# Graph attention with residual and layer normalisation, sparse path with dense fallback

A Trainium2 kernel in raw Bass, and a series of changes to it. Each change is traced through the code, then its result is given.

The first loops run in four turns: PE projects thirty-two node tiles into keys and values, ACT copies them to `row`, SP stores them in `kv_table`, and PE and DVE pack adjacency rows into keys and decode up to sixteen neighbours per node. Nodes are then sorted by degree into places (`places`, `find_places`, `write_order`, `lists`), in two halves of sixteen tiles. In the main loop the Pool queue gathers each tile's `x` rows and neighbour rows into `xq` and a 25-slot `arena`; DVE scores, softens and weighs them, PE sums and projects, and ACT copies, joins and normalises before Pool scatters the rows to `out`. Counting semaphores such as `kv_in`, `weighted`, `pv_ps`, `y_ps` and `near_ok` order the engines, and the placement plan `ROOM` says which tile's `pv_ps` frees a slot range. A flag counts breaches of the sparse limits and selects a dense path under `If(crowded > 0)`.

## The inputs

The reference program's inputs, by name, type and shape:

~~~text
x: float32 [4096, 256]
adj: float32 [4096, 4096]
L0_gnn_Wks: float32 [8, 256, 64]
L0_gnn_Wqs: float32 [8, 256, 64]
L0_gnn_Wvs: float32 [8, 256, 64]
L0_gnn_Wo: float32 [8, 64, 256]
~~~

## The kernel

This version passes the check below. Parts that the changes do not touch are left out, as marked.

~~~python
import numpy as np
import concourse.bass as bass
from concourse import mybir
from contextlib import ExitStack
def graph_attention_resnorm_kernel(nc, x, adj, wks, wqs, wvs, wo, out):
    fp32 = mybir.dt.float32
    bf16 = mybir.dt.bfloat16
    i32 = mybir.dt.int32
    u32 = mybir.dt.uint32
    ALU = mybir.AluOpType
    ACT = mybir.ActivationFunctionType
    AX = mybir.AxisListType
    P = 128
    N, D = x.shape
    H, _, KD = wks.shape
    HK = H * KD
    T = N // P
    DC = D // P
    HC = HK // P
    EPS = 1e-5
    BIG = 1e16
    SCALE = float(KD) ** -0.5
    BANK = 512
    NB = N // BANK
    DIGITS = N // BANK
    KEY = BANK
    SEGS = 4
    SEG = BANK // SEGS
    LEVELS = 3
    BIAS = 127 * KEY
    NEAR = 16
    CAND = LEVELS * SEGS * 8
    GT = 16
    G = T // GT
    CAPS = [12, 5, 5, 4, 4, 4, 3, 3, 3, 3, 2, 2, 2, 2, 2, 1]
    LIMITS = [(0, 1, 12), (1, 3, 5), (3, 6, 4), (6, 10, 3), (10, 15, 2), (15, 16, 1)]
    ORDER = [15, 12, 7, 13, 3, 10, 2, 9, 11, 0, 14, 5, 4, 8, 1, 6] + [GT + i for i in (2, 11, 12, 8, 4, 3, 10, 13, 1, 7, 5, 6, 14, 9, 15, 0)]
    CAP = [CAPS[i % GT] for i in ORDER]
    SLOTS = 25
    def rooms():
        user = [-1] * SLOTS
        plan = []
        for t, c in enumerate(CAP):
            a = min(range(SLOTS - c + 1), key=lambda a: (max(user[a:a + c]), a))
            plan.append((a, max(user[a:a + c]) + 1))
            user[a:a + c] = [t] * c
        return plan
    ROOM = rooms()
    PIECE = 6
    WEIGHED = 3
    TURNS, TILES, SCANS, BATCH = 4, 8, 6, 3
    EARLY = TURNS * SCANS + 1
    BATCHES = [(a, min(BATCH, T - a)) for a in range(0, T, BATCH)]
    STEPS = 4 + 4 * LEVELS + 1 + 3 * BATCH + 3
    NBAD = 2 * len(BATCHES) + G * len(LIMITS)
    RING = 8
    SIDES = 4
    RESULTS = 6
    X_AHEAD = 2
    LAG = 7
    LATE_FROM = 1
    SORT_AT = 9
    ORDER_AT = 10
    ORDER_PARTS = 2
    LISTS_AT = 12
    HALF = N // 2
    kv = nc.dram_tensor("kv_table", (N, 2 * HK), fp32, kind="Internal").ap()
    order = nc.dram_tensor("order_table", (N, 1 + NEAR), i32, kind="Internal").ap()
    ctx = ExitStack()
    with ctx:
        def sb(name, shape, dt=fp32):
            return ctx.enter_context(nc.sbuf_tensor(name, shape, dt))
        def sem(name):
            return ctx.enter_context(nc.semaphore(name))
# ... lines 75 to 135 left out
        def carve(shape):
            n = int(np.prod(shape[1:]))
            v = spare[0:shape[0], taken[0]:taken[0] + n]
            taken[0] += n
            return v.rearrange("p (a c) -> p a c", c=shape[2]) if len(shape) == 3 else v
# ... lines 141 to 158 left out
        banks = [ctx.enter_context(nc.psum_tensor(f"bank{i}", [P, BANK], fp32)) for i in range(8)]
        PACK, XT, KV = 0, 2, 4
        XQ_PS, OT_PS, Q_PS, O_PS, Y_PS = 2, 3, 4, 6, 7
# ... lines 162 to 269 left out
        adj_t = adj.rearrange("(t p) m -> t p m", p=P)
        adj_v = adj.rearrange("(t p) (h m) -> t h p m", p=P, h=2)
        kv_v = kv.rearrange("(t p) c -> t p c", p=P)
        order_g = order.rearrange("(g i p) c -> g p i c", i=GT, p=P)
        kv_h = kv.rearrange("(t p) (g k) -> p t g k", p=P, k=KD)
        kv_b = kv.rearrange("(b t p) (g k) -> b p t g k", p=P, t=4, k=KD)
        out_t = out.rearrange("(t p) d -> t p d", p=P)
        def gathered(t):
            return arena[:, ROOM[t][0]:ROOM[t][0] + CAP[t], :]
        def weighings(t):
            return sum(-(-CAP[i] // WEIGHED) for i in range(t))
        def late_tile(v):
            return EARLY + v - LATE_FROM if 0 <= v - LATE_FROM < T - EARLY else None
        def scanned(e):
            return 3 * (e // 4) + e % 4 if e % 4 < 3 else None
        def every_turn(eng, turn, between):
            turn(0, first=True)
            with eng.Fori(1, TURNS - 1) as i:
                turn(i)
            between()
            turn(TURNS - 1, last=True)
        @block.sync
        def _(sp):
            for n in range(2):
                sp.dma_start(row[:, n, 2 * HK:], x_v[n, :, :]).then_inc(x_in[n], 16)
            for c in range(DC):
                for j, wsrc in enumerate((wks, wvs)):
# ... lines 297 to 301 left out
            def load_adj(t, b, first=False):
                if not first:
                    sp.wait_ge(adj_used, t - 1)
                sp.dma_start(adj_sb[:, b, :, :].rearrange("p h m -> p (h m)"), adj_t[t, :, :]).then_inc(adj_in[b], 16)
            def store(n, b):
                sp.wait_ge(kv_copied, n * 2 + 2)
                sp.sem_inc(passed_sp, 1)
                sp.dma_start(kv_v[n, :, :], row[:, b, 0:2 * HK]).then_inc(rows_out[b], 16)
            def turn(i, first=False, last=False):
                for e in range(TILES):
                    n = i * TILES + e
                    if not (last and e >= TILES - 2):
                        b = (e + 2) % 4
                        if not (first and e < 2):
                            sp.wait_ge(xT_ps, n - 1)
                            sp.sem_inc(passed_sp, 1)
                        sp.dma_start(row[:, b, 2 * HK:], x_v[n + 2, :, :]).then_inc(x_in[b], 16)
                    j = scanned(e)
                    if j is not None:
                        load_adj(i * SCANS + j + 1, (j + 1) % 2, first=(first and j == 0))
                    if not (first and e < 2):
                        store(n - 2, (e - 2) % 4)
            def read_order(g):
                sp.wait_ge(order_out, (g + 1) * (16 * GT))
                sp.dma_start(srt[:, g * GT:(g + 1) * GT, :], order_g[g, :, :, :]).then_inc(order_in, 16)
            def other_weights():
                for c in range(DC):
                    sp.dma_start(w[:, c, 2 * HK:].rearrange("p (h k) -> p h k", h=H),
                                 wqs[:, c * P:(c + 1) * P, :].rearrange("h p k -> p h k")).then_inc(wq_in, 16)
                sp.dma_start(wo_sb[:], wo.rearrange("h k o -> (h k) o").rearrange("(c p) o -> p c o", p=P)).then_inc(wo_in, 16)
            every_turn(sp, turn, other_weights)
            for n in (T - 2, T - 1):
                store(n, n % 4)
            read_order(0)
            for t in range(TURNS * SCANS + 1, T):
                if t == EARLY + 1:
                    sp.wait_ge(kv_in[LATE_FROM], 16 * CAP[LATE_FROM])
                load_adj(t, t % 2)
            read_order(1)
            sp.wait_ge(flag_ok, 1)
            crowded = sp.value_load(flag[0:1, 0:1], min_val=0, max_val=1 << 20)
            sp.wait_ge(sparse_done, 1)
            with sp.If(crowded > 0):
                sp.dma_start(res[:], x.rearrange("(t p) d -> p t d", p=P)).then_inc(g_res_in, 16)
                with sp.Fori(0, H) as h:
                    sp.wait_ge(g_head_done, h * T + 1)
                    sp.dma_start(vh[:], kv_h[:, :, H + h, :]).then_inc(g_head_in, 16)
                    sp.dma_start(woh[:], wo[h, :, :]).then_inc(g_head_in, 16)
                    sp.dma_start(wqh[:], wqs[h, :, :].rearrange("(c p) k -> p c k", p=P)).then_inc(g_head_in, 16)
                    with sp.Fori(0, NB) as b:
                        sp.wait_ge(g_kT_ps, h * NB + b + 1)
# ... lines 353 to 363 left out
        def _(pool):
# ... lines 365 to 373 left out
            nc.gpsimd.memset(ones[:], 1.0).then_inc(sort_consts, 1)
            nc.gpsimd.iota(degrees[:], [[-1, NEAR], [0, GT]], base=NEAR, channel_multiplier=0,
                           allow_small_or_imprecise_dtypes=True).then_inc(sort_consts, 1)
            nc.gpsimd.iota(nodes[:], [[P, T]], base=0, channel_multiplier=1).then_inc(sort_consts, 1)
            pool.wait_ge(before_zero, 1)
            nc.gpsimd.affine_select(out=before[:], in_=before[:], compare_op=ALU.is_gt, fill=-1.0, base=0,
                                    pattern=[[1, P]], channel_multiplier=-1).then_inc(sort_consts, 1)
            nc.gpsimd.memset(arena[:], 0.0).then_inc(arena_zero, 1)
            pool.wait_ge(arena_zero, 1)
            def write_order(g, part=0, parts=1):
                pool.wait_ge(rank_ok, g + 1)
                for i in range(g * GT + part * GT // parts, g * GT + (part + 1) * GT // parts):
                    nc.gpsimd.indirect_dma_start(order[:, :], bass.IndirectOffsetOnAxis(ap=rank[:, i:i + 1], axis=0),
                                                 rec[:, i, :], None).then_inc(order_out, 16)
            write_order(0)
            for b in range(4):
                pool.wait_ge(rows_out[b], 16 * (T // 4))
            def fetch_x(t):
                place = ORDER[t]
                pool.wait_ge(near_ok, t // GT + 1)
                if t >= RING:
                    pool.wait_ge(y_ps, t - RING + 1)
                nc.gpsimd.indirect_dma_start(xq[:, t % RING, :], None, x[:, :],
                                             bass.IndirectOffsetOnAxis(ap=near[:, place, 0:1], axis=0)).then_inc(xq_in[t % RING], 16)
            def fetch(t):
                place = ORDER[t]
                if ROOM[t][1]:
                    pool.wait_ge(pv_ps, ROOM[t][1])
                for a in range(CAP[t]):
                    nc.gpsimd.indirect_dma_start(gathered(t)[:, a, :], None, kv[:, :],
                                                 bass.IndirectOffsetOnAxis(ap=near[:, place, 1 + a:2 + a], axis=0),
                                                 bounds_check=N - 1, oob_is_err=False).then_inc(kv_in[t % RING], 16)
            def give(t):
                pool.wait_ge(normed, t + 1)
                nc.gpsimd.indirect_dma_start(out[:, :], bass.IndirectOffsetOnAxis(ap=near[:, ORDER[t], 0:1], axis=0),
                                             joined_sb[:, t % RESULTS, :], None).then_inc(given[t % RESULTS], 16)
            for t in range(X_AHEAD):
                fetch_x(t)
            for t in range(T + LAG):
                if t + X_AHEAD < T:
                    fetch_x(t + X_AHEAD)
                if t < T:
                    fetch(t)
                if 0 <= t - ORDER_AT < ORDER_PARTS:
                    write_order(1, t - ORDER_AT, ORDER_PARTS)
                if t >= LAG:
                    give(t - LAG)
            for b in range(RESULTS):
                pool.wait_ge(given[b], 16 * len(range(b, T, RESULTS)))
            pool.sem_inc(sparse_done, 1)
        @block.tensor
        def _(pe):
            pe.wait_ge(ident_ok, 1)
            pe.wait_ge(digits_ok, 2 + DIGITS)
            pe.wait_ge(w_in, 16 * 2 * DC)
            def pack(t, b, first=False):
                pe.wait_ge(diag_ok, t + 1)
                if not first:
                    pe.wait_ge(keys_ok, t - 1)
                packed_ps = banks[PACK + b][:]
                halves = adj_sb[:, b, :, :].rearrange("p h m -> p (h m)").bitcast(bf16).rearrange("p (m two) -> p m two", two=2)
                for k in range(DIGITS):
                    last = nc.tensor.matmul(packed_ps, digit[:, k, :], halves[:, k * BANK:(k + 1) * BANK, 1],
                                            start=(k == 0), stop=False)
                last.then_inc(adj_used, 1)
                nc.tensor.matmul(packed_ps, ones2[:], column[:], start=False, stop=True).then_inc(packed, 1)
# ... lines 440 to 453 left out
            def places(g):
                flat = onehot[:].rearrange("p d t -> p (d t)")
                pe.wait_ge(onehot_ok, g + 1)
                nc.tensor.matmul(banks[PACK][:, 0:NEAR * GT], ones[:], flat, start=True, stop=True)
                nc.tensor.matmul(banks[PACK][:, NEAR * GT:2 * NEAR * GT], before[:], flat, start=True,
                                 stop=True).then_inc(place_ps, 1)
            def turn(i, first=False, last=False):
                for e in range(TILES):
                    project(i * TILES + e, e % 4, i * (TILES // 4) + e // 4 + 1, first=(first and e < 2))
# ... lines 463 to 469 left out
                    if last and e == 3:
                        pe.wait_ge(keys_ok, i * SCANS + 3)
                        places(0)
            pe.wait_ge(sort_consts, 4)
            every_turn(pe, turn, lambda: None)
            def turned(t):
                pe.wait_ge(xq_in[t % RING], (t // RING + 1) * 16)
                for c in range(DC):
                    last = nc.tensor.transpose(banks[XQ_PS][:, c * P:(c + 1) * P], xq[:, t % RING, c * P:(c + 1) * P], ident[:])
                last.then_inc(xqT_ps, 1)
            def query(t):
                if t >= 2:
                    pe.wait_ge(shifted, t - 1)
                pe.wait_ge(xqT_ok, t + 1)
                for c in range(DC):
                    last = nc.tensor.matmul(banks[Q_PS + t % 2][:], xT[:, 0, c, :], w[:, c, 2 * HK:],
                                            start=(c == 0), stop=(c == DC - 1))
                last.then_inc(q_ps, 1)
            def accumulate(t):
                v = gathered(t)
                done = weighings(t)
                for a in range(CAP[t]):
                    if a % WEIGHED == 0:
                        done += 1
                        pe.wait_ge(weighted, done)
                    last = nc.tensor.matmul(banks[O_PS][:], ident[:], v[:, a, HK:], start=(a == 0), stop=(a == CAP[t] - 1))
                last.then_inc(pv_ps, 1)
            def turn_sum(t):
                pe.wait_ge(o_copied, t + 1)
                for k in range(HC):
                    last = nc.tensor.transpose(banks[OT_PS][:, k * P:(k + 1) * P], o_sb[:, k * P:(k + 1) * P], ident[:])
                last.then_inc(oT_ps, 1)
            def project_sum(t):
                if t:
                    pe.wait_ge(joined, t)
                nc.tensor.matmul(banks[Y_PS][:, 0:D], ident[:], xq[:, t % RING, :], start=True, stop=False)
                pe.wait_ge(oT_copied, t + 1)
                for k in range(HC):
                    last = nc.tensor.matmul(banks[Y_PS][:, 0:D], oT_sb[:, k, :], wo_sb[:, k, :],
                                            start=False, stop=(k == HC - 1))
                last.then_inc(y_ps, 1)
            for t in range(TURNS * SCANS, EARLY):
                pack(t, t % 2)
            pe.wait_ge(wq_in, 16 * DC)
            pe.wait_ge(wo_in, 16)
            pe.wait_ge(kv_copied, 2 * T)
            for t in range(2):
                turned(t)
                query(t)
            turned(2)
            for v in range(T + 1):
                if v == SORT_AT:
                    places(1)
                if v:
                    accumulate(v - 1)
                scanning = late_tile(v) is not None
                if scanning:
                    pack(late_tile(v), late_tile(v) % 2)
                elif v + 2 < T:
                    query(v + 2)
                if v:
                    turn_sum(v - 1)
                if scanning:
                    query(v + 2)
                if v + 3 < T:
                    turned(v + 3)
                if v:
                    project_sum(v - 1)
            pe.wait_ge(bad_ok, 1)
            nc.tensor.matmul(banks[PACK][:, 0:NBAD], ones_f[:, 0:P], bad[:], start=True, stop=True).then_inc(bad_ps, 1)
            pe.wait_ge(flag_ok, 1)
            crowded = pe.value_load(flag[0:1, 0:1], min_val=0, max_val=1 << 20)
            pe.wait_ge(sparse_done, 1)
            with pe.If(crowded > 0):
                for count in (g_head_done, g_kT_ps, g_qT_ps, g_pT_ps, g_pv, g_s_ps):
                    pe.sem_inc(count, 1)
                with pe.Fori(0, H) as h:
# ... lines 547 to 556 left out
                    with pe.Fori(0, T) as t:
# ... lines 558 to 594 left out
                        pe.sem_inc(passed_pe, 1)
                        nc.tensor.transpose(banks[1][0:KD, 0:P], o_n[:], ident[:]).then_inc(g_oT_ps, 1)
                        pe.wait_ge(g_oT_ok, n + 1)
                        pe.wait_ge(g_res, n + 1)
                        nc.tensor.matmul(banks[7][:, 0:D], oT[:], woh[:], start=True, stop=True).then_inc(g_head_done, 1)
        @block.scalar
        def _(act):
            nc.scalar.preload_act_table_set("natural_log_exp_and_others")
            def turn(i, first=False, last=False):
                for e in range(TILES):
                    n = i * TILES + e
# ... lines 606 to 608 left out
                    nc.scalar.copy(xT[:, e % 2, :, :],
                                   banks[XT + e % 2][:, 0:D].rearrange("p (c q) -> p c q", c=DC)).then_inc(xT_ok, 1)
                    if not (first and e < 4):
                        act.wait_ge(rows_out[e % 4], i * 32 + (e // 4) * 16)
                    for j in range(2):
                        act.wait_ge(kv_ps, n * 2 + j + 1)
                        nc.scalar.copy(row[:, e % 4, j * HK:(j + 1) * HK], banks[KV + 2 * (e % 2) + j][:]).then_inc(kv_copied, 1)
            every_turn(act, turn, lambda: None)
            act.wait_ge(eps_ok, 1)
            def turned(t):
                act.wait_ge(xqT_ps, t + 1)
                if t == 0:
                    act.wait_ge(kv_ps, 2 * T)
                nc.scalar.copy(xT[:, 0, :, :], banks[XQ_PS][:, 0:D].rearrange("p (c q) -> p c q", c=DC)).then_inc(xqT_ok, 1)
            def weights(t):
                s = t % SIDES
                act.wait_ge(shifted, t + 1)
                nc.scalar.activation(pr[:, s, 0:CAP[t], :], lg[:, s, 0:CAP[t], :], ACT.Exp).then_inc(exps, 1)
            def copies(t):
                act.wait_ge(pv_ps, t + 1)
                nc.scalar.copy(o_sb[:], banks[O_PS][:]).then_inc(o_copied, 1)
                act.wait_ge(oT_ps, t + 1)
                nc.scalar.copy(oT_sb[:].rearrange("p c q -> p (c q)"), banks[OT_PS][:]).then_inc(oT_copied, 1)
            def join(t):
                r = t % RESULTS
                act.wait_ge(y_ps, t + 1)
                if t >= RESULTS:
                    act.wait_ge(given[r], 16 * (t // RESULTS))
                nc.scalar.copy(joined_sb[:, r, :], banks[Y_PS][:, 0:D]).then_inc(joined, 1)
            def norm(t):
                s = t % SIDES
                r = t % RESULTS
                act.wait_ge(moments, t + 1)
                nc.scalar.activation(lnv[:, s, :], mv4[:, s, 1:2], ACT.Ln, bias=eps[:, 0:1]).then_inc(ln_ok, 1)
                nc.scalar.activation(less[:, s, :], mv4[:, s, 0:1], ACT.Copy, scale=-1.0).then_inc(less_ok, 1)
                act.wait_ge(ln_ok, t + 1)
                nc.scalar.activation(rs4[:, s, :], lnv[:, s, :], ACT.Exp, scale=-0.5).then_inc(rs_ok, 1)
                act.wait_ge(less_ok, t + 1)
                act.wait_ge(rs_ok, t + 1)
                nc.scalar.activation(shift[:, s, :], less[:, s, :], ACT.Copy, scale=rs4[:, s, 0:1]).then_inc(shift_ok, 1)
                act.wait_ge(shift_ok, t + 1)
                nc.scalar.activation(joined_sb[:, r, :], joined_sb[:, r, :], ACT.Identity, bias=shift[:, s, 0:1],
                                     scale=rs4[:, s, 0:1]).then_inc(normed, 1)
            for t in range(3):
                turned(t)
            for v in range(T + 3):
                if v < T:
                    weights(v)
                if 1 <= v <= T:
                    copies(v - 1)
                if v + 3 < T:
                    turned(v + 3)
                if 1 <= v <= T:
                    join(v - 1)
                if v >= 3:
                    norm(v - 3)
            act.wait_ge(flag_ok, 1)
            crowded = act.value_load(flag[0:1, 0:1], min_val=0, max_val=1 << 20)
            act.wait_ge(sparse_done, 1)
            with act.If(crowded > 0):
                for count in (g_kT_ok, g_pT_ok):
                    act.sem_inc(count, 1)
                with act.Fori(0, H) as h:
                    with act.Fori(0, NB) as b:
                        act.wait_ge(g_kT_ps, h * NB + b + 1 + 1)
                        act.wait_ge(g_head_done, h * T + 1)
                        nc.scalar.copy(kT[:, bass.ds(b * BANK, BANK)], banks[0][0:KD, :]).then_inc(g_kT_ok, 1)
                    with act.Fori(0, T) as t:
                        n = h * T + t
# ... lines 678 to 680 left out
                        act.wait_ge(g_s_ps, n * NB + 1)
                        nc.scalar.copy(qT[:], banks[0][0:KD, 0:P]).then_inc(g_qT_ok, 1)
                        act.wait_ge(g_max, n + 1)
                        nc.scalar.activation(logits[:], logits[:], ACT.Exp, bias=nmax[:, 0:1],
# ... lines 685 to 692 left out
                        act.wait_ge(g_oT_ps, n + 1)
                        nc.scalar.copy(oT[:], banks[1][0:KD, 0:P]).then_inc(g_oT_ok, 1)
                act.wait_ge(eps_ok, 1)
                with act.Fori(0, T) as t:
# ... lines 697 to 699 left out
        def _(dve):
# ... lines 701 to 704 left out
            for k in range(DIGITS):
                nc.vector.tensor_scalar(digit[:, k, :], ident[:], float(KEY << k), None, ALU.mult).then_inc(digits_ok, 1)
            nc.vector.memset(base[:], 0.0).then_inc(base_ok, 1)
            dve.wait_ge(sort_consts, 4)
            nc.vector.tensor_copy(rec[:, :, 0], nodes[:]).then_inc(named, 1)
            def itself(t, b, loads):
                dve.wait_ge(adj_in[b], loads * 16)
                d = adj_sb[:, b, :, :].rearrange("p h m -> p (h m)")[:, bass.ds(t * P, P)]
                nc.vector.tensor_tensor(d, d, ident[:], ALU.max).then_inc(diag_ok, 1)
            def largest(t, b, j):
                dve.wait_ge(packed, t + 1)
                dve.sem_inc(passed_dve, 1)
                for e in range(SEGS):
                    last = nc.vector.max(keys[:, j, e * 8:(e + 1) * 8], banks[PACK + b][:, e * SEG:(e + 1) * SEG])
                last.then_inc(keys_ok, 1)
            def decode(i, size=BATCH):
                n = [0]
                of = slice(0, size)
                tiles = bass.ds(i * BATCH, size)
                def count(ins):
                    n[0] += 1
                    ins.then_inc(decoded, 1)
                def settle():
                    dve.wait_ge(decoded, i * STEPS + n[0])
                dve.wait_ge(keys_ok, i * BATCH + size)
                count(nc.vector.tensor_scalar(col[:, of], keys[:, of], KEY - 1, None, ALU.bitwise_and))
                count(nc.vector.tensor_scalar(bits[:, of], keys[:, of], KEY.bit_length() - 1, None, ALU.logical_shift_right))
                settle()
                count(nc.vector.tensor_copy(val[:, 0, of, :], bits[:, of]))
                eighth = bits[:, of].rearrange("p t (g e) -> p t g e", e=8)[:, :, :, 7]
                count(nc.vector.tensor_reduce(crowd[:, bass.ds(i, 1)], eighth, AX.XY, ALU.max))
                settle()
                for lv in range(LEVELS):
                    raw = val[:, lv, of, :].bitcast(i32)
                    count(nc.vector.tensor_scalar(power[:, of], raw, 0x7F800000, None, ALU.bitwise_and))
                    count(nc.vector.tensor_scalar(expo[:, of], raw, 23, None, ALU.logical_shift_right))
                    settle()
                    count(nc.vector.scalar_tensor_tensor(out=cand[:, of, lv * SEGS * 8:(lv + 1) * SEGS * 8], in0=expo[:, of],
                                                         scalar=float(KEY), in1=col[:, of], op0=ALU.mult, op1=ALU.add))
                    count(nc.vector.tensor_tensor(val[:, lv + 1, of, :], val[:, lv, of, :], power[:, of].bitcast(fp32),
                                                  ALU.subtract))
                    settle()
                count(nc.vector.tensor_reduce(crowd[:, bass.ds(i + len(BATCHES), 1)], val[:, LEVELS, of, :], AX.XY, ALU.max))
                dve.sem_inc(passed_dve, 1)
                for j in range(size):
                    count(nc.vector.max(top[:, j, 0:8], cand[:, j, :]))
                settle()
                dve.sem_inc(passed_dve, 1)
                for j in range(size):
                    count(nc.vector.match_replace(cand2[:, j, :], top[:, j, 0:8], cand[:, j, :], 0.0))
                settle()
                dve.sem_inc(passed_dve, 1)
                for j in range(size):
                    count(nc.vector.max(top[:, j, 8:16], cand2[:, j, :]))
                settle()
                count(nc.vector.tensor_scalar(rec[:, tiles, 1:], top[:, of], float(-BIAS), None, ALU.add))
                count(nc.vector.tensor_scalar(listed[:, of], top[:, of], float(BIAS), None, ALU.is_ge))
                settle()
                count(nc.vector.tensor_reduce(degree[:, tiles], listed[:, of], AX.X, ALU.add))
                assert n[0] == STEPS - 3 * (BATCH - size)
            def count_degrees(g):
                done = [(i + 1) * STEPS - 3 * (BATCH - size) for i, (a, size) in enumerate(BATCHES) if a < (g + 1) * GT]
                dve.wait_ge(decoded, done[-1])
                nc.vector.tensor_tensor(onehot[:], degree[:, g * GT:(g + 1) * GT].unsqueeze(1).to_broadcast([P, NEAR, GT]),
                                        degrees[:], ALU.is_equal).then_inc(onehot_ok, 1)
            def find_places(g):
                flat = place[:].rearrange("p d t -> p (d t)")
                n = NEAR * GT
                def settled(k):
                    dve.wait_ge(placed, g * 3 + k)
                dve.wait_ge(base_ok, g + 1)
                dve.wait_ge(place_ps, g + 1)
                nc.vector.tensor_tensor_scan(flat, ones_f[:, 0:n], banks[PACK][:, 0:n], base[:, 0:1], ALU.mult,
                                             ALU.add).then_inc(placed, 1)
                settled(1)
                nc.vector.tensor_scalar(base[:], base[:], float(GT * P), None, ALU.add).then_inc(base_ok, 1)
                nc.vector.tensor_tensor(flat, flat, banks[PACK][:, n:2 * n], ALU.add).then_inc(placed, 1)
                settled(2)
                nc.vector.tensor_tensor(flat, flat, onehot[:].rearrange("p d t -> p (d t)"), ALU.mult).then_inc(placed, 1)
                settled(3)
                dve.wait_ge(named, 1)
                with nc.allow_low_precision(reason="whole numbers below N"):
                    nc.vector.tensor_reduce(rank[:, g * GT:(g + 1) * GT], place[:].rearrange("p d t -> p t d"), AX.X,
                                            ALU.add).then_inc(rank_ok, 1)
            def lists(g):
                ts = slice(g * GT, (g + 1) * GT)
                dve.wait_ge(order_in, g * 16 + 16)
                nc.vector.scalar_tensor_tensor(out=near[:, ts, :], in0=srt[:, ts, :], scalar=-1.0, in1=srt[:, ts, :],
                                               op0=ALU.mult, op1=ALU.max).then_inc(near_ok, 1)
                nc.vector.tensor_scalar(mask[:, ts, :], srt[:, ts, 1:], 0.0, -BIG, ALU.is_lt, ALU.mult).then_inc(mask_ok, 1)
                for n, (t0, t1, c) in enumerate(LIMITS):
                    k = g * len(LIMITS) + n
                    nc.vector.tensor_reduce(excess[:, k:k + 1], srt[:, g * GT + t0:g * GT + t1, 1 + c], AX.X,
                                            ALU.max).then_inc(excess_ok, 1)
            def scan(i, j, last=False):
                itself(i * SCANS + j + 1, (j + 1) % 2, i * (SCANS // 2) + (j + 1) // 2 + 1)
                largest(i * SCANS + j, j % 2, j % BATCH)
            def turn(i, first=False, last=False):
                for j in range(SCANS):
                    scan(i, j)
                    if j == BATCH - 1:
                        if last:
                            find_places(0)
                        decode(i * (SCANS // BATCH))
                if not last:
                    decode(i * (SCANS // BATCH) + 1)
            itself(0, 0, 1)
            every_turn(dve, turn, lambda: count_degrees(0))
            lists(0)
            decode(TURNS * (SCANS // BATCH) - 1)
            for t in range(TURNS * SCANS, EARLY):
                largest(t, t % 2, t % BATCH)
            def score(t):
                s = t % SIDES
                c = CAP[t]
                k = gathered(t)[:, :, 0:HK]
                q = banks[Q_PS + t % 2][:]
                dve.wait_ge(q_ps, t + 1)
                dve.wait_ge(kv_in[t % RING], 16 * sum(CAP[t % RING:t + 1:RING]))
                done = sum(-(-CAP[i] // PIECE) for i in range(t))
                for a in range(0, c, PIECE):
                    b = min(a + PIECE, c)
                    if done:
                        dve.wait_ge(scores, done)
                    done += 1
                    nc.vector.tensor_tensor(prod[:, 0:b - a, :], k[:, a:b, :], q.unsqueeze(1).to_broadcast([P, b - a, HK]),
                                            ALU.mult).then_inc(products, 1)
                    dve.wait_ge(products, done)
                    nc.vector.tensor_reduce(lg[:, s, a:b, :], prod[:, 0:b - a, :].rearrange("p c (h k) -> p c h k", h=H),
                                            AX.X, ALU.add).then_inc(scores, 1)
            def soften(t):
                if t < T:
                    s = t % SIDES
                    c = CAP[t]
                    l = lg[:, s, 0:c, :]
                    dve.wait_ge(mask_ok, t // GT + 1)
                    dve.wait_ge(scores, sum(-(-CAP[i] // PIECE) for i in range(t + 1)))
                    nc.vector.scalar_tensor_tensor(out=l, in0=l, scalar=SCALE,
                                                   in1=mask[:, ORDER[t], 0:c].unsqueeze(2).to_broadcast([P, c, H]),
                                                   op0=ALU.mult, op1=ALU.add).then_inc(masked, 1)
                if t:
                    s1 = (t - 1) % SIDES
                    c1 = CAP[t - 1]
                    p = pr[:, s1, 0:c1, :]
                    dve.wait_ge(exps, t)
                    nc.vector.tensor_reduce(sm[:, s1, :], p.rearrange("p c h -> p h c"), AX.X, ALU.add).then_inc(sums, 1)
                if t < T:
                    dve.wait_ge(masked, t + 1)
                    nc.vector.tensor_reduce(mx[:, s, :], l.rearrange("p c h -> p h c"), AX.X, ALU.max).then_inc(maxima, 1)
                if t:
                    dve.wait_ge(sums, t)
                    nc.vector.reciprocal(inv[:, s1, :], sm[:, s1, :]).then_inc(inverses, 1)
                if t < T:
                    dve.wait_ge(maxima, t + 1)
                    nc.vector.tensor_tensor(l, l, mx[:, s, :].unsqueeze(1).to_broadcast([P, c, H]),
                                            ALU.subtract).then_inc(shifted, 1)
                if t:
                    dve.wait_ge(inverses, t)
                    nc.vector.tensor_tensor(p, p, inv[:, s1, :].unsqueeze(1).to_broadcast([P, c1, H]),
                                            ALU.mult).then_inc(probs, 1)
            def weigh(t):
                c = CAP[t]
                val4 = gathered(t)[:, :, HK:].rearrange("p c (h k) -> p c h k", h=H)
                dve.wait_ge(probs, t + 1)
                for a in range(0, c, WEIGHED):
                    b = min(a + WEIGHED, c)
                    p = pr[:, t % SIDES, a:b, :].unsqueeze(3).to_broadcast([P, b - a, H, KD])
                    nc.vector.tensor_tensor(val4[:, a:b], val4[:, a:b], p, ALU.mult).then_inc(weighted, 1)
            def row_moments(t):
                s = t % SIDES
                dve.wait_ge(joined, t + 1)
                nc.vector.bn_stats(st[:, s, :], joined_sb[:, t % RESULTS, :]).then_inc(half_moments, 1)
                dve.wait_ge(half_moments, t + 1)
                nc.vector.bn_aggr(mv4[:, s, :], st[:, s, :]).then_inc(moments, 1)
            for v in range(T + 3):
                t = late_tile(v)
                done = late_tile(v - 1)
                if v < T:
                    score(v)
                if v == LISTS_AT:
                    lists(1)
                if t is not None:
                    itself(t, t % 2, t // 2 + 1)
                if v <= T:
                    soften(v)
                if 1 <= v <= T:
                    weigh(v - 1)
                if v >= 3:
                    row_moments(v - 3)
                if done is not None:
                    largest(done, done % 2, done % BATCH)
                    if done % BATCH == BATCH - 1 or done == T - 1:
                        decode(done // BATCH, done % BATCH + 1)
                if done == T - 1:
                    count_degrees(1)
                if v == SORT_AT:
                    find_places(1)
            dve.wait_ge(excess_ok, G * len(LIMITS))
            nc.vector.tensor_scalar(bad[:, 0:len(BATCHES)], crowd[:, 0:len(BATCHES)], 1.0, None, ALU.is_ge).then_inc(bad_part, 1)
            nc.vector.tensor_scalar(bad[:, len(BATCHES):2 * len(BATCHES)], crowd[:, len(BATCHES):], 0.0, None,
                                    ALU.is_gt).then_inc(bad_part, 1)
            dve.wait_ge(bad_part, 2)
            nc.vector.tensor_scalar(bad[:, 2 * len(BATCHES):], excess[:], 0.0, None, ALU.is_ge).then_inc(bad_ok, 1)
            dve.wait_ge(bad_ps, 1)
            with nc.allow_low_precision(reason="a count"):
                nc.vector.tensor_reduce(flag[:], banks[PACK][:, 0:NBAD], AX.X, ALU.add).then_inc(flag_ok, 1)
            dve.wait_ge(flag_ok, 1)
            crowded = dve.value_load(flag[0:1, 0:1], min_val=0, max_val=1 << 20)
            dve.wait_ge(sparse_done, 1)
            with dve.If(crowded > 0):
# ... lines 915 to 917 left out
                with dve.Fori(0, H) as h:
                    with dve.Fori(0, T) as t:
# ... lines 920 to 923 left out
                        dve.wait_ge(g_diag, n + 1)
                        nc.vector.tensor_scalar(logits[:], logits[:], -1.0, BIG, ALU.add, ALU.mult).then_inc(g_bias, 1)
                        dve.wait_ge(g_bias, n + 1)
                        for c in range(NB):
                            dve.wait_ge(g_s_ps, n * NB + c + 1 + 1)
                            piece = logits[:, c * BANK:(c + 1) * BANK]
                            nc.vector.scalar_tensor_tensor(out=piece, in0=banks[2 + c % 2][:], scalar=SCALE, in1=piece,
                                                           op0=ALU.mult, op1=ALU.add).then_inc(g_logits, 1)
                        dve.wait_ge(g_logits, (n + 1) * NB + 1)
                        nc.vector.tensor_reduce(nmax[:], logits[:], AX.X, ALU.max, negate=True).then_inc(g_max, 1)
# ... lines 934 to 936 left out
                        dve.wait_ge(g_pv, (n + 1) * NB + 1)
                        nc.vector.tensor_scalar(o_n[:], banks[6][:, 0:KD], rinv[:, 0:1], None, ALU.mult).then_inc(g_o, 1)
                        dve.wait_ge(g_head_done, n + 1 + 1)
                        r = res[:, bass.ds(t, 1), :].rearrange("p a d -> p (a d)")
                        nc.vector.tensor_tensor(r, r, banks[7][:, 0:D], ALU.add).then_inc(g_res, 1)
                dve.wait_ge(g_res, H * T + 1)
                with dve.Fori(0, T) as t:
# ... lines 944 to 951 left out
                    dve.wait_ge(g_mv, t + 1)
                    nc.vector.tensor_scalar(r, r, mv[:, 0:1], rstd[:, 0:1], ALU.subtract, ALU.mult).then_inc(g_ln, 1)
_INS = ['x', 'adj', 'L0_gnn_Wks', 'L0_gnn_Wqs', 'L0_gnn_Wvs', 'L0_gnn_Wo']
def kernel(**inputs):
# ... lines 956 to 961 left out
    for name in _INS:
        a = _np.ascontiguousarray(inputs[name])
        arrays[f"in_{name}_dram"] = a
        args.append(nc.dram_tensor(f"in_{name}_dram", a.shape, _mybir.dt.from_np(a.dtype), kind="ExternalInput").ap())
    shape = inputs['x'].shape
    args.append(nc.dram_tensor("out_0_dram", shape, _mybir.dt.float32, kind="ExternalOutput").ap())
# ... lines 968 to 971 left out
~~~

## The check

Each version is built for the chip and then run in the instruction-level simulator with its race detector on. The run must end, and the outputs must be finite and agree with the reference within bounds. A version can fail by a data race (a PSUM bank conflict among them), a semaphore race, a deadlock, NaN or inf, wrong values, a read of memory that it has not written, or a refusal by the build. The simulator fills memory that was never written with NaN and refuses most reads of bytes that still belong to an earlier tile.

## Change 1, to the kernel above

~~~diff
--- before.py
+++ after.py
@@ -34,7 +34,7 @@
     G = T // GT
     CAPS = [12, 5, 5, 4, 4, 4, 3, 3, 3, 3, 2, 2, 2, 2, 2, 1]
     LIMITS = [(0, 1, 12), (1, 3, 5), (3, 6, 4), (6, 10, 3), (10, 15, 2), (15, 16, 1)]
-    ORDER = [15, 12, 7, 13, 3, 10, 2, 9, 11, 0, 14, 5, 4, 8, 1, 6] + [GT + i for i in (2, 11, 12, 8, 4, 3, 10, 13, 1, 7, 5, 6, 14, 9, 15, 0)]
+    ORDER = [4, 15, 9, 12, 8, 1, 10, 5, 0, 11, 14, 13, 7, 3, 6, 2] + [GT + i for i in (13, 1, 14, 10, 3, 4, 6, 8, 5, 9, 11, 12, 2, 7, 15, 0)]
     CAP = [CAPS[i % GT] for i in ORDER]
     SLOTS = 25
     def rooms():
@@ -47,7 +47,6 @@
         return plan
     ROOM = rooms()
     PIECE = 6
-    WEIGHED = 3
     TURNS, TILES, SCANS, BATCH = 4, 8, 6, 3
     EARLY = TURNS * SCANS + 1
     BATCHES = [(a, min(BATCH, T - a)) for a in range(0, T, BATCH)]
@@ -58,11 +57,9 @@
     RESULTS = 6
     X_AHEAD = 2
     LAG = 7
-    LATE_FROM = 1
-    SORT_AT = 9
+    SORT_AT = 8
     ORDER_AT = 10
-    ORDER_PARTS = 2
-    LISTS_AT = 12
+    LISTS_AT = 11
     HALF = N // 2
     kv = nc.dram_tensor("kv_table", (N, 2 * HK), fp32, kind="Internal").ap()
     order = nc.dram_tensor("order_table", (N, 1 + NEAR), i32, kind="Internal").ap()
@@ -276,10 +273,6 @@
         out_t = out.rearrange("(t p) d -> t p d", p=P)
         def gathered(t):
             return arena[:, ROOM[t][0]:ROOM[t][0] + CAP[t], :]
-        def weighings(t):
-            return sum(-(-CAP[i] // WEIGHED) for i in range(t))
-        def late_tile(v):
-            return EARLY + v - LATE_FROM if 0 <= v - LATE_FROM < T - EARLY else None
         def scanned(e):
             return 3 * (e // 4) + e % 4 if e % 4 < 3 else None
         def every_turn(eng, turn, between):
@@ -333,9 +326,8 @@
             for n in (T - 2, T - 1):
                 store(n, n % 4)
             read_order(0)
+            sp.wait_ge(kv_in[1], 16 * CAP[1])
             for t in range(TURNS * SCANS + 1, T):
-                if t == EARLY + 1:
-                    sp.wait_ge(kv_in[LATE_FROM], 16 * CAP[LATE_FROM])
                 load_adj(t, t % 2)
             read_order(1)
             sp.wait_ge(flag_ok, 1)
@@ -380,9 +372,9 @@
                                     pattern=[[1, P]], channel_multiplier=-1).then_inc(sort_consts, 1)
             nc.gpsimd.memset(arena[:], 0.0).then_inc(arena_zero, 1)
             pool.wait_ge(arena_zero, 1)
-            def write_order(g, part=0, parts=1):
+            def write_order(g):
                 pool.wait_ge(rank_ok, g + 1)
-                for i in range(g * GT + part * GT // parts, g * GT + (part + 1) * GT // parts):
+                for i in range(g * GT, (g + 1) * GT):
                     nc.gpsimd.indirect_dma_start(order[:, :], bass.IndirectOffsetOnAxis(ap=rank[:, i:i + 1], axis=0),
                                                  rec[:, i, :], None).then_inc(order_out, 16)
             write_order(0)
@@ -414,8 +406,8 @@
                     fetch_x(t + X_AHEAD)
                 if t < T:
                     fetch(t)
-                if 0 <= t - ORDER_AT < ORDER_PARTS:
-                    write_order(1, t - ORDER_AT, ORDER_PARTS)
+                if t == ORDER_AT:
+                    write_order(1)
                 if t >= LAG:
                     give(t - LAG)
             for b in range(RESULTS):
@@ -486,12 +478,9 @@
                                             start=(c == 0), stop=(c == DC - 1))
                 last.then_inc(q_ps, 1)
             def accumulate(t):
+                pe.wait_ge(weighted, t + 1)
                 v = gathered(t)
-                done = weighings(t)
                 for a in range(CAP[t]):
-                    if a % WEIGHED == 0:
-                        done += 1
-                        pe.wait_ge(weighted, done)
                     last = nc.tensor.matmul(banks[O_PS][:], ident[:], v[:, a, HK:], start=(a == 0), stop=(a == CAP[t] - 1))
                 last.then_inc(pv_ps, 1)
             def turn_sum(t):
@@ -522,9 +511,9 @@
                     places(1)
                 if v:
                     accumulate(v - 1)
-                scanning = late_tile(v) is not None
+                scanning = EARLY + v < T
                 if scanning:
-                    pack(late_tile(v), late_tile(v) % 2)
+                    pack(EARLY + v, (EARLY + v) % 2)
                 elif v + 2 < T:
                     query(v + 2)
                 if v:
@@ -866,10 +855,8 @@
                 c = CAP[t]
                 val4 = gathered(t)[:, :, HK:].rearrange("p c (h k) -> p c h k", h=H)
                 dve.wait_ge(probs, t + 1)
-                for a in range(0, c, WEIGHED):
-                    b = min(a + WEIGHED, c)
-                    p = pr[:, t % SIDES, a:b, :].unsqueeze(3).to_broadcast([P, b - a, H, KD])
-                    nc.vector.tensor_tensor(val4[:, a:b], val4[:, a:b], p, ALU.mult).then_inc(weighted, 1)
+                nc.vector.tensor_tensor(val4, val4, pr[:, t % SIDES, 0:c, :].unsqueeze(3).to_broadcast([P, c, H, KD]),
+                                        ALU.mult).then_inc(weighted, 1)
             def row_moments(t):
                 s = t % SIDES
                 dve.wait_ge(joined, t + 1)
@@ -877,13 +864,12 @@
                 dve.wait_ge(half_moments, t + 1)
                 nc.vector.bn_aggr(mv4[:, s, :], st[:, s, :]).then_inc(moments, 1)
             for v in range(T + 3):
-                t = late_tile(v)
-                done = late_tile(v - 1)
+                t = EARLY + v
                 if v < T:
                     score(v)
                 if v == LISTS_AT:
                     lists(1)
-                if t is not None:
+                if t < T:
                     itself(t, t % 2, t // 2 + 1)
                 if v <= T:
                     soften(v)
@@ -891,12 +877,12 @@
                     weigh(v - 1)
                 if v >= 3:
                     row_moments(v - 3)
-                if done is not None:
-                    largest(done, done % 2, done % BATCH)
-                    if done % BATCH == BATCH - 1 or done == T - 1:
-                        decode(done // BATCH, done % BATCH + 1)
-                if done == T - 1:
-                    count_degrees(1)
+                if v and t - 1 < T:
+                    largest(t - 1, (t - 1) % 2, (t - 1) % BATCH)
+                    if t % BATCH == 0 or t == T:
+                        decode((t - 1) // BATCH, (t - 1) % BATCH + 1)
+                    if t == T:
+                        count_degrees(1)
                 if v == SORT_AT:
                     find_places(1)
             dve.wait_ge(excess_ok, G * len(LIMITS))
~~~

The change reorders tiles in `ORDER`, weighs each tile with one multiply, starts late scans at step 0, holds them behind `kv_in[1]`, writes `order_table`'s second half in one go, and moves the second sort earlier. Two things are to be checked: whether `accumulate`'s `weighted` waits match one increment per tile, and whether `places(1)`, `write_order(1)` and `lists(1)` each wait only on work reachable before them.

`weigh(t)` now issues one `nc.vector.tensor_tensor` over all `c` slots, and it carries one `.then_inc(weighted, 1)`. DVE calls it once per tile in steps 1 to 32, so the count after `weigh(t)` is t + 1. `accumulate(t)` waits for exactly t + 1 before its first matmul, so thirty-two increments meet thirty-two waits and each covers a whole tile.

Late tiles are 25 + v, so `largest(31)` and `count_degrees(1)` fall in DVE step 7. SP's hold on `kv_in[1]` is met by `fetch(1)`, which has a fresh slot and no `pv_ps` wait. `places(1)` opens PE step 8, and `find_places(1)` ends DVE step 8 with `rank_ok` at 2. That step scores tile 8, gathered before `write_order(1)`, which follows `fetch(10)`.

The room waits of `fetch(8)` to `fetch(11)` are `pv_ps` 5, 6, 6 and 6, all met by PE step 6; each later `fetch(t)` waits for at most t - 4, so for a tile weighed before `score(t)`. Thirty-two scatters bring `order_out` to 512 and SP brings `order_in` to 32. `lists(1)` follows `score(11)`, and `fetch(11)` stands three Pool iterations ahead of `fetch_x(16)`, the first wait for `near_ok` 2.

Verdict: it passes the check.

Result: the version passed the check.

## Change 2, on top of change 1

~~~diff
--- before.py
+++ after.py
@@ -34,7 +34,7 @@
     G = T // GT
     CAPS = [12, 5, 5, 4, 4, 4, 3, 3, 3, 3, 2, 2, 2, 2, 2, 1]
     LIMITS = [(0, 1, 12), (1, 3, 5), (3, 6, 4), (6, 10, 3), (10, 15, 2), (15, 16, 1)]
-    ORDER = [4, 15, 9, 12, 8, 1, 10, 5, 0, 11, 14, 13, 7, 3, 6, 2] + [GT + i for i in (13, 1, 14, 10, 3, 4, 6, 8, 5, 9, 11, 12, 2, 7, 15, 0)]
+    ORDER = [15, 14, 13, 12, 11, 10, 9, 8, 7, 6, 0, 5, 4, 3, 2, 1] + [GT + i for i in (1, 2, 3, 4, 5, 6, 0, 7, 8, 9, 10, 11, 12, 13, 14, 15)]
     CAP = [CAPS[i % GT] for i in ORDER]
     SLOTS = 25
     def rooms():
@@ -48,7 +48,7 @@
     ROOM = rooms()
     PIECE = 6
     TURNS, TILES, SCANS, BATCH = 4, 8, 6, 3
-    EARLY = TURNS * SCANS + 1
+    EARLY = TURNS * SCANS
     BATCHES = [(a, min(BATCH, T - a)) for a in range(0, T, BATCH)]
     STEPS = 4 + 4 * LEVELS + 1 + 3 * BATCH + 3
     NBAD = 2 * len(BATCHES) + G * len(LIMITS)
@@ -57,9 +57,9 @@
     RESULTS = 6
     X_AHEAD = 2
     LAG = 7
-    SORT_AT = 8
-    ORDER_AT = 10
-    LISTS_AT = 11
+    SORT_AT = 9
+    ORDER_AT = 12
+    LISTS_AT = 13
     HALF = N // 2
     kv = nc.dram_tensor("kv_table", (N, 2 * HK), fp32, kind="Internal").ap()
     order = nc.dram_tensor("order_table", (N, 1 + NEAR), i32, kind="Internal").ap()
@@ -317,17 +317,15 @@
             def read_order(g):
                 sp.wait_ge(order_out, (g + 1) * (16 * GT))
                 sp.dma_start(srt[:, g * GT:(g + 1) * GT, :], order_g[g, :, :, :]).then_inc(order_in, 16)
-            def other_weights():
-                for c in range(DC):
-                    sp.dma_start(w[:, c, 2 * HK:].rearrange("p (h k) -> p h k", h=H),
-                                 wqs[:, c * P:(c + 1) * P, :].rearrange("h p k -> p h k")).then_inc(wq_in, 16)
-                sp.dma_start(wo_sb[:], wo.rearrange("h k o -> (h k) o").rearrange("(c p) o -> p c o", p=P)).then_inc(wo_in, 16)
-            every_turn(sp, turn, other_weights)
+            every_turn(sp, turn, lambda: None)
             for n in (T - 2, T - 1):
                 store(n, n % 4)
             read_order(0)
-            sp.wait_ge(kv_in[1], 16 * CAP[1])
-            for t in range(TURNS * SCANS + 1, T):
+            for c in range(DC):
+                sp.dma_start(w[:, c, 2 * HK:].rearrange("p (h k) -> p h k", h=H),
+                             wqs[:, c * P:(c + 1) * P, :].rearrange("h p k -> p h k")).then_inc(wq_in, 16)
+            sp.dma_start(wo_sb[:], wo.rearrange("h k o -> (h k) o").rearrange("(c p) o -> p c o", p=P)).then_inc(wo_in, 16)
+            for t in range(EARLY + 1, T):
                 load_adj(t, t % 2)
             read_order(1)
             sp.wait_ge(flag_ok, 1)
@@ -497,8 +495,6 @@
                     last = nc.tensor.matmul(banks[Y_PS][:, 0:D], oT_sb[:, k, :], wo_sb[:, k, :],
                                             start=False, stop=(k == HC - 1))
                 last.then_inc(y_ps, 1)
-            for t in range(TURNS * SCANS, EARLY):
-                pack(t, t % 2)
             pe.wait_ge(wq_in, 16 * DC)
             pe.wait_ge(wo_in, 16)
             pe.wait_ge(kv_copied, 2 * T)
@@ -507,23 +503,20 @@
                 query(t)
             turned(2)
             for v in range(T + 1):
+                if v:
+                    accumulate(v - 1)
+                if v + 2 < T:
+                    query(v + 2)
+                if EARLY + v < T:
+                    pack(EARLY + v, (EARLY + v) % 2)
                 if v == SORT_AT:
                     places(1)
                 if v:
-                    accumulate(v - 1)
-                scanning = EARLY + v < T
-                if scanning:
-                    pack(EARLY + v, (EARLY + v) % 2)
-                elif v + 2 < T:
-                    query(v + 2)
+                    turn_sum(v - 1)
                 if v:
-                    turn_sum(v - 1)
-                if scanning:
-                    query(v + 2)
+                    project_sum(v - 1)
                 if v + 3 < T:
                     turned(v + 3)
-                if v:
-                    project_sum(v - 1)
             pe.wait_ge(bad_ok, 1)
             nc.tensor.matmul(banks[PACK][:, 0:NBAD], ones_f[:, 0:P], bad[:], start=True, stop=True).then_inc(bad_ps, 1)
             pe.wait_ge(flag_ok, 1)
@@ -640,17 +633,16 @@
                                      scale=rs4[:, s, 0:1]).then_inc(normed, 1)
             for t in range(3):
                 turned(t)
-            for v in range(T + 3):
+            for v in range(T + 2):
                 if v < T:
                     weights(v)
                 if 1 <= v <= T:
                     copies(v - 1)
+                    join(v - 1)
                 if v + 3 < T:
                     turned(v + 3)
-                if 1 <= v <= T:
-                    join(v - 1)
-                if v >= 3:
-                    norm(v - 3)
+                if v >= 2:
+                    norm(v - 2)
             act.wait_ge(flag_ok, 1)
             crowded = act.value_load(flag[0:1, 0:1], min_val=0, max_val=1 << 20)
             act.wait_ge(sparse_done, 1)
@@ -801,8 +793,6 @@
             every_turn(dve, turn, lambda: count_degrees(0))
             lists(0)
             decode(TURNS * (SCANS // BATCH) - 1)
-            for t in range(TURNS * SCANS, EARLY):
-                largest(t, t % 2, t % BATCH)
             def score(t):
                 s = t % SIDES
                 c = CAP[t]
@@ -863,20 +853,18 @@
                 nc.vector.bn_stats(st[:, s, :], joined_sb[:, t % RESULTS, :]).then_inc(half_moments, 1)
                 dve.wait_ge(half_moments, t + 1)
                 nc.vector.bn_aggr(mv4[:, s, :], st[:, s, :]).then_inc(moments, 1)
-            for v in range(T + 3):
+            for v in range(T + 2):
                 t = EARLY + v
                 if v < T:
                     score(v)
-                if v == LISTS_AT:
-                    lists(1)
-                if t < T:
+                if t < T and v:
                     itself(t, t % 2, t // 2 + 1)
                 if v <= T:
                     soften(v)
                 if 1 <= v <= T:
                     weigh(v - 1)
-                if v >= 3:
-                    row_moments(v - 3)
+                if 2 <= v:
+                    row_moments(v - 2)
                 if v and t - 1 < T:
                     largest(t - 1, (t - 1) % 2, (t - 1) % BATCH)
                     if t % BATCH == 0 or t == T:
@@ -885,6 +873,8 @@
                         count_degrees(1)
                 if v == SORT_AT:
                     find_places(1)
+                if v == LISTS_AT:
+                    lists(1)
             dve.wait_ge(excess_ok, G * len(LIMITS))
             nc.vector.tensor_scalar(bad[:, 0:len(BATCHES)], crowd[:, 0:len(BATCHES)], 1.0, None, ALU.is_ge).then_inc(bad_part, 1)
             nc.vector.tensor_scalar(bad[:, len(BATCHES):2 * len(BATCHES)], crowd[:, len(BATCHES):], 0.0, None,
~~~

The change lowers `EARLY` to 24, reorders `ORDER`, moves the second sort later, loads query and output weights after the turns, and reorders loop steps on three engines. Two things are to be checked: whether `lists(1)` can raise `near_ok` without needing anything queued behind `fetch_x(16)`, and whether `turned` reuses `banks[XQ_PS]` and `xT` only after the preceding copy and `query` are done.

`fetch_x(16)` opens Pool iteration 14, behind `fetch(13)`, `write_order(1)` in iteration 12 and `give(6)`. `lists(1)` ends DVE step 13, after `score(13)`, `weigh(12)` and `row_moments(11)`. `fetch(13)` waits for `pv_ps` 10, raised in PE step 10. `row_moments(11)` waits for `joined` 12: `project_sum(11)` precedes `turned(15)` in PE step 12, and `join(11)` needs `given[5]` at 16, from `give(5)` in iteration 12. Late tiles are 24 + v, so `count_degrees(1)` falls in DVE step 8 and `find_places(1)` raises `rank_ok` to 2 in DVE step 9, so `order_in` can reach 32. Everything needed is queued ahead of `fetch_x(16)`. The room waits of the new `ORDER` are at most t - 3, so each names a tile weighed before `score(t)`.

In PE step v, `query(v + 2)` waits for `xqT_ok` v + 3, so ACT has copied `turned(v + 2)` out of `banks[XQ_PS]` before `turned(v + 3)`, last in the step, overwrites it. ACT's next write to `xT[:, 0, :, :]` waits for `xqT_ps` v + 4, raised by the last transpose of `turned(v + 3)`. The Trainium skill's page "TensorE: Matmul & The Clock Gate" has matmuls complete in program order, so `query(v + 2)` has finished reading `xT` by then.

Verdict: it passes the check.

Result: the version passed the check.

## Change 3, on top of change 2

~~~diff
--- before.py
+++ after.py
@@ -34,7 +34,7 @@
     G = T // GT
     CAPS = [12, 5, 5, 4, 4, 4, 3, 3, 3, 3, 2, 2, 2, 2, 2, 1]
     LIMITS = [(0, 1, 12), (1, 3, 5), (3, 6, 4), (6, 10, 3), (10, 15, 2), (15, 16, 1)]
-    ORDER = [15, 14, 13, 12, 11, 10, 9, 8, 7, 6, 0, 5, 4, 3, 2, 1] + [GT + i for i in (1, 2, 3, 4, 5, 6, 0, 7, 8, 9, 10, 11, 12, 13, 14, 15)]
+    ORDER = [15, 14, 13, 12, 11, 10, 9, 8, 0, 7, 6, 5, 4, 3, 2, 1] + [GT + i for i in (1, 2, 3, 4, 5, 6, 7, 0, 8, 9, 10, 11, 12, 13, 14, 15)]
     CAP = [CAPS[i % GT] for i in ORDER]
     SLOTS = 25
     def rooms():
~~~

The change moves the twelve-slot tile from step 10 to 8 in the first group and from step 22 to 23 in the second. Two things are to be checked: whether every `pv_ps` wait that `ROOM` gives `fetch(t)` names a tile whose `weigh` precedes `score(t)`, and whether `score`'s cumulative `kv_in` thresholds count exactly the gathers issued for its tile and earlier ones in that ring slot.

A wait for `pv_ps` p needs `accumulate(p - 1)`, and `weigh(p - 1)` runs in DVE step p, after `score(p)`; the fetch of tile t is safe when p is at most t - 1. Tiles 0 to 7 fill slots 0 to 16. Tile 8 needs twelve slots and takes 0 to 11, last used by tile 6, so p is 7: `weigh(6)` in step 7 precedes `score(8)`. Tiles 9 and 10 take fresh slots. Tiles 11 to 22 wait for 8, 9, 9, 11, 12, 14, 15, 11, 16, 16, 15 and 17. Tile 23 takes slots 3 to 14 and waits for 21; the rest wait for 18 to 24. Every p is at most t - 1.

Each fetch issues `CAP[t]` gathers of 16. Ring slot 0 holds capacities 1, 12, 5 and 3, giving thresholds 16, 208, 288 and 336; slot 7 holds 3, 5, 12 and 1, giving 48, 128, 320 and 336. `fetch(t + 8)` follows `fetch_x(t + 8)`, which waits for `y_ps` t + 1, hence for `project_sum(t)`, after `score(t)`. No later gather can fill a threshold early.

Verdict: it passes the check.

Result: the version passed the check.
